# A change to a kernel

A Trainium2 kernel in raw Bass. Each change is traced through the code before it is run; then its result is given, and at the end why.

## The inputs

From the reference program:

~~~python
kernel_name = 'mk_conv_seq_d2_conv_nchw1024_62cbb2'
~~~

The reference program's inputs, by name, type and shape:

~~~text
x: float32 [64, 1024, 14, 14]
L0_conv_w1: float32 [256, 1024, 1, 1]
L0_conv_b1: float32 [256]
L0_conv_g1: float32 [256]
L0_conv_be1: float32 [256]
L0_conv_w2: float32 [256, 256, 3, 3]
L0_conv_b2: float32 [256]
L0_conv_g2: float32 [256]
L0_conv_be2: float32 [256]
L0_conv_w3: float32 [1024, 256, 1, 1]
L0_conv_b3: float32 [1024]
L0_conv_g3: float32 [1024]
L0_conv_be3: float32 [1024]
L0_conv_residual_scale: float32 [1]
L1_conv_w1: float32 [64, 128, 144]
L1_conv_b1: float32 [8192]
L1_conv_w2: float32 [64, 16, 128]
L1_conv_b2: float32 [1024]
~~~

## The kernel

This version passes the check below. Parts that the changes do not touch are left out, as marked.

~~~python
from contextlib import ExitStack
import numpy as np
import concourse.bass as bass
from concourse import mybir
F32 = mybir.dt.float32
F32R = mybir.dt.float32r
ACT = mybir.ActivationFunctionType
ALU = mybir.AluOpType
P = 128
N_IMG, C_IN, H, W = 64, 1024, 14, 14
C_MID = 256
PAIRS = N_IMG // 2
COLS = 2 * H * W
T = N_IMG * H * W
PAD = 2 * (H + 2) * (W + 2)
KT = C_IN // P
MT = C_MID // P
BODIES = PAIRS // 2
TAPS = [(r, c) for r in (-1, 0, 1) for c in (-1, 0, 1)]
BN_EPS = 1e-5
GROUPS, GC, HID = 64, 16, 128
SHIFTS = [(0, 0)] + [t for t in TAPS if t != (0, 0)]
PASSES = 4
WPP = GROUPS // PASSES
WT = 3
OCT = 8
LAG = 6
BANKS = 4
HB = 8
QUARTER = P // 4
W_STAGES = (0, 2, 6, 10, 14)
W_STEPS = W_STAGES[-1]
def group_of(k):
    return pow(9, -1, GROUPS) * k % GROUPS
def shift_of(k, tile):
    s = (9 * group_of(k) * GC) // C_IN
    return s + 1 if tile and k // OCT + 1 == KT else s
PARAMS = {}
_at = 0
for _name, _n in (("b1", MT), ("g1", MT), ("be1", MT), ("b2", MT), ("g2", MT), ("be2", MT),
                  ("b3", KT), ("g3", KT), ("be3", KT), ("rs", 1), ("hid_b", GROUPS), ("out_b", KT)):
    PARAMS[_name] = (_at, _at + _n)
    _at += _n
N_PARAMS = _at
def build(nc, x, w1, w2, w3, wmain, wside, wout_a, wout_b, params, out):
    y3 = nc.dram_tensor("y3_spill", [C_IN, T], F32).ap()
    x_t = x.rearrange("(t p) n -> p t n", p=P)
    y3_t = y3.rearrange("(t p) n -> p t n", p=P)
    out_t = out.rearrange("(t p) n -> p t n", p=P)
    with ExitStack() as ctx:
        par = ctx.enter_context(nc.sbuf_tensor("par", [P, N_PARAMS], F32))
        coef = ctx.enter_context(nc.sbuf_tensor("coef", [P, KT, 2], F32))
        mv = ctx.enter_context(nc.sbuf_tensor("mv", [P, KT, 2], F32))
        tmp = ctx.enter_context(nc.sbuf_tensor("tmp", [P, 4, KT], F32))
        sp = ctx.enter_context(nc.sbuf_tensor("sp", [P, 8], F32))
        par_in = ctx.enter_context(nc.semaphore("par_in"))
        def pv(name):
            a, b = PARAMS[name]
            return par[:, a:b]
        with ExitStack() as mid:
            y = mid.enter_context(nc.sbuf_tensor("y", [P, MT, T], F32))
            stats = mid.enter_context(nc.sbuf_tensor("stats", [P, MT, PAIRS, 6], F32))
            conv1(nc, x_t, w1, y, stats, par, params, par_in, pv, sp)
            conv2(nc, w2, y, stats, mv, tmp, coef, pv)
            conv3(nc, w3, y, stats, mv, tmp, coef, pv, y3_t)
        layer1(nc, x, x_t, y3, y3_t, out_t, wmain, wside, wout_a, wout_b, mv, tmp, coef, pv, sp)
def split(nc, dve, hi, lo, v, done, count):
    nc.vector.tensor_copy(hi, v).then_inc(done, 1)
    dve.wait_ge(done, count + 1)
    nc.vector.tensor_tensor(lo, v, hi.bitcast(F32), ALU.subtract).then_inc(done, 1)
    return count + 2
def bn_coefficients(nc, dve, step, count, scale, shift, mv, tmp, b, g, be, n, sqrt_in, sqrt_out, by=None):
    def then(ins):
        nonlocal count
        count += 1
        ins.then_inc(step, 1)
        dve.wait_ge(step, count)
    mean, var = mv[:, 0:n, 0], mv[:, 0:n, 1]
    v, r, e, m = (tmp[:, i, 0:n] for i in range(4))
    then(nc.vector.tensor_tensor(m, mean, b, ALU.add))
    nc.vector.tensor_scalar(v, var, BN_EPS, None, ALU.add).then_inc(sqrt_in, 1)
    dve.wait_ge(sqrt_out, 1)
    then(nc.vector.reciprocal(r, r))
    then(nc.vector.tensor_tensor(e, v, r, ALU.mult))
    then(nc.vector.tensor_tensor(e, e, r, ALU.mult))
    then(nc.vector.tensor_scalar(e, e, -0.5, 1.5, ALU.mult, ALU.add))
    then(nc.vector.tensor_tensor(r, r, e, ALU.mult))
    then(nc.vector.tensor_tensor(scale, r, g, ALU.mult))
    then(nc.vector.tensor_tensor(m, b, m, ALU.subtract))
    then(nc.vector.tensor_tensor(m, m, scale, ALU.mult))
    then(nc.vector.tensor_tensor(shift, m, be, ALU.add))
    if by is not None:
        then(nc.vector.tensor_scalar(scale, scale, by, None, ALU.mult))
        then(nc.vector.tensor_scalar(shift, shift, by, None, ALU.mult))
    return count
# ... lines 96 to 99 left out
def conv1(nc, x_t, w1, y, stats, par, params, par_in, pv, sp):
    with ExitStack() as c:
        sb = lambda name, shape, dt: c.enter_context(nc.sbuf_tensor(name, shape, dt))
        sem = lambda name: c.enter_context(nc.semaphore(name))
# ... lines 104 to 109 left out
        ps = c.enter_context(nc.psum_tensor("a_ps", [P, 4, 512], F32))
# ... lines 111 to 118 left out
        def _(sync):
            sync.dma_start(w_f[:, :, :], w1.rearrange("(t p) m -> p t m", p=P)).then_inc(w_in, 16)
            def load(n, s):
                sync.dma_start(x_f[:, s, :, :], x_t[:, :, bass.ds(n * COLS, COLS)]).then_inc(x_in[s], 16)
            for s in range(2):
                load(s, s)
            sync.dma_start(par[:, :], params).then_inc(par_in, 16)
            def body(i, last):
                for s in range(2):
                    if not last:
                        sync.wait_ge(lo_done, i * 2 + s + 1)
                        load(i * 2 + s + 2, s)
            over_bodies(sync, body)
            sync.wait_ge(par_in, 16)
        @block.scalar
        def _(act):
            def hi(s, uses):
                act.wait_ge(x_in[s], uses * 16)
                nc.scalar.activation(x_hi[:, s, :, :], x_f[:, s, :, :], ACT.Copy).then_inc(hi_done, 1)
            for s in range(2):
                hi(s, 1)
            softplus_act(nc, act, sp, sp_step, sp_exp, sp_ln)
            def body(i, last):
                for s in range(2):
                    for m in range(MT):
                        act.wait_ge(conv_done, i * 4 + 2 * s + m + 1)
                        nc.scalar.activation(y[:, m, bass.ds((i * 2 + s) * COLS, COLS)], ps[:, 2 * s + m, 0:COLS],
                                             ACT.Copy).then_inc(y_done, 1)
                    if not last:
                        hi(s, i + 2)
            over_bodies(act, body)
        @block.vector
        def _(dve):
            dve.wait_ge(w_in, 16)
            split(nc, dve, w_hi[:, :, :], w_lo[:, :, :], w_f[:, :, :], w_split, 0)
            def lo(s, n):
                dve.wait_ge(hi_done, n + 1)
                nc.vector.tensor_tensor(x_lo[:, s, :, :], x_f[:, s, :, :], x_hi[:, s, :, :].bitcast(F32),
                                        ALU.subtract).then_inc(lo_done, 1)
            for s in range(2):
                lo(s, s)
            dve.wait_ge(par_in, 16)
            softplus_dve(nc, dve, sp, pv("rs"), sp_step, sp_exp, sp_ln)
            def body(i, last):
                for s in range(2):
                    for m in range(MT):
                        dve.wait_ge(y_done, i * 4 + 2 * s + m + 1)
                        nc.vector.bn_stats(stats[:, m, bass.ds(i * 2 + s, 1), :].rearrange("p a b -> p (a b)"),
                                           y[:, m, bass.ds((i * 2 + s) * COLS, COLS)])
                    if not last:
                        lo(s, i * 2 + s + 2)
            over_bodies(dve, body)
        @block.tensor
        def _(pe):
            pe.wait_ge(w_split, 2)
            def body(i, last):
                for s in range(2):
                    pe.wait_ge(lo_done, i * 2 + s + 1)
                    for m in range(MT):
                        steps = [(w, v, k) for k in range(KT) for w, v in ((w_hi, x_hi), (w_lo, x_hi), (w_hi, x_lo))]
                        for at, (w, v, k) in enumerate(steps):
                            last_mm = nc.tensor.matmul(ps[:, 2 * s + m, 0:COLS], w[:, k, m * P:(m + 1) * P],
                                                       v[:, s, k, :], start=at == 0, stop=at == len(steps) - 1)
                        last_mm.then_inc(conv_done, 1)
            over_bodies(pe, body)
def conv2(nc, w2, y, stats, mv, tmp, coef, pv):
# ... lines 185 to 187 left out
    with ExitStack() as c:
        sb = lambda name, shape, dt: c.enter_context(nc.sbuf_tensor(name, shape, dt))
        sem = lambda name: c.enter_context(nc.semaphore(name))
# ... lines 191 to 201 left out
        bank = [[c.enter_context(nc.psum_tensor(f"b_m{f}{m}", [P, 512], F32)) for m in range(MT)] for f in range(4)]
        w_in = [sem(f"b_w_in{k}") for k in range(MT)]
        w_step, pads_done = sem("b_w_step"), sem("b_pads_done")
# ... lines 205 to 215 left out
        def _(sync):
            w2_t = w2.rearrange("(t p) (a b) m -> p t a b m", p=P, a=3)
            for k in range(MT):
                sync.dma_start(w_f[k], w2_t[:, k, :, :, :]).then_inc(w_in[k], 16)
            for k in range(MT):
                sync.wait_ge(w_in[k], 16)
        @block.gpsimd
        def _(pool):
            nc.gpsimd.memset(z[:, :], 0.0).then_inc(pads_done, 1)
            z_rows = z[:, :].rearrange("p (i h w) -> p i h w", h=H + 2, w=W + 2)
            row = lambda a: z_rows[:, :, a:a + H - 1:2, :]
            v_rows = v_f[:, :, :].rearrange("p k (i h w) -> p (k i) h w", i=4, w=W + 2)
            def transform(u):
                pool.wait_ge(z_done, u + 1)
                for f, (a, b, op) in enumerate(((0, 2, ALU.subtract), (1, 2, ALU.add), (2, 1, ALU.subtract),
                                                (1, 3, ALU.subtract))):
                    if f or not (isinstance(u, int) and u == 0):
                        pool.wait_ge(lo_done, u * 4 + f)
                    nc.gpsimd.tensor_tensor(v_rows, row(a), row(b), op).then_inc(v_done, 1)
            transform(0)
            with pool.Fori(1, units) as u:
                transform(u)
        @block.scalar
        def _(act):
            act.wait_ge(sqrt_in, 1)
            nc.scalar.activation(tmp[:, 1, 0:MT], tmp[:, 0, 0:MT], ACT.Sqrt).then_inc(sqrt_out, 1)
            act.wait_ge(bn_done, 1)
            act.wait_ge(pads_done, 1)
            def relu(u):
                for k in range(MT):
                    src = y[:, k, bass.ds(u * 2 * COLS, 2 * COLS)].rearrange("p (i h w) -> p i h w", h=H, w=W)
                    dst = z[:, :].rearrange("p (k i h w) -> p k i h w", k=MT, h=H + 2, w=W + 2)
                    ins = nc.scalar.activation(dst[:, k, :, 1:1 + H, 1:1 + W], src, ACT.Relu, bias=coef[:, k, 1:2],
                                               scale=coef[:, k, 0:1])
                ins.then_inc(z_done, 1)
            def hi(u, f):
                act.wait_ge(v_done, u * 4 + f + 1)
                nc.scalar.activation(v_hi[:, f, :, :], v_f[:, :, :], ACT.Copy).then_inc(hi_done, 1)
            relu(0)
            for f in range(4):
                hi(0, f)
            def unit(u, last):
                if not last:
                    act.wait_ge(v_done, u * 4 + 4)
                    relu(u + 1)
                for f in range(4):
                    act.wait_ge(mm_done, u * 4 + f + 1)
                    if f == 2:
                        for m in range(MT):
                            nc.scalar.activation(m2_f[:, m, :], bank[2][m][:, 0:COLS], ACT.Copy).then_inc(m2_done, 1)
                    if not last:
                        hi(u + 1, f)
            over_units(act, unit)
# ... lines 269 to 283 left out
            def then(ins):
                nonlocal count
                count += 1
                ins.then_inc(w_step, 1)
                dve.wait_ge(w_step, count)
# ... lines 289 to 338 left out
        @block.tensor
        def _(pe):
            ready = (2 * MT, 4 * MT + 8 * MT - 2 * MT, 12 * MT, 12 * MT)
            def unit(u, last):
                for f in range(4):
                    if isinstance(u, int) and u == 0:
                        pe.wait_ge(w_step, ready[f])
                    elif f == 0:
                        pe.wait_ge(even_done, u * 2)
                    pe.wait_ge(lo_done, u * 4 + f + 1)
                    for m in range(MT):
                        steps = [(w, v, k, b) for k in range(MT) for b in range(3)
                                 for w, v in ((w_hi, v_hi), (w_lo, v_hi), (w_hi, v_lo))]
                        for at, (w, v, k, b) in enumerate(steps):
                            rhs = v[:, f, k, :].rearrange("p (r w) -> p r w", w=W + 2)[:, :, b:b + W]
                            ins = nc.tensor.matmul(bank[f][m][:, 0:COLS], w[:, k, f, b, m * P:(m + 1) * P], rhs,
                                                   start=at == 0, stop=at == len(steps) - 1)
                    ins.then_inc(mm_done, 1)
            over_units(pe, unit)
def inner(v, r=0, c=0):
    return v.rearrange("p (i h w) -> p i h w", i=2, h=H + 2)[:, :, 1 + r:1 + r + H, 1 + c:1 + c + W]
def rows(v):
    return v.rearrange("p (i h w) -> p i h w", i=2, h=H)
def softplus_dve(nc, dve, sp, rs, step, exp_done, ln_done):
    col = lambda i: sp[:, i:i + 1]
    n = [0]
    def then(ins):
        n[0] += 1
        ins.then_inc(step, 1)
        dve.wait_ge(step, n[0])
    then(nc.vector.tensor_scalar(col(1), rs, -1.0, None, ALU.mult))
# ... lines 370 to 381 left out
    then(nc.vector.tensor_tensor(col(0), col(0), col(4), ALU.add))
def softplus_act(nc, act, sp, step, exp_done, ln_done):
    act.wait_ge(step, 2)
    nc.scalar.activation(sp[:, 2:3], sp[:, 1:2], ACT.Exp).then_inc(exp_done, 1)
    act.wait_ge(step, 3)
    nc.scalar.activation(sp[:, 4:5], sp[:, 3:4], ACT.Ln).then_inc(ln_done, 1)
def conv3(nc, w3, y, stats, mv, tmp, coef, pv, y3_t):
    with ExitStack() as c:
        sb = lambda name, shape, dt: c.enter_context(nc.sbuf_tensor(name, shape, dt))
        sem = lambda name: c.enter_context(nc.semaphore(name))
# ... lines 392 to 399 left out
        ps = c.enter_context(nc.psum_tensor("c_ps", [P, 8, 512], F32))
# ... lines 401 to 408 left out
        def _(sync):
            sync.dma_start(w_f[:, :, :], w3.rearrange("(t p) m -> p t m", p=P)).then_inc(w_in, 16)
            def body(i, last):
                for s in range(2):
                    sync.wait_ge(y_done, (i * 2 + s + 1) * KT)
                    sync.dma_start(y3_t[:, :, bass.ds((i * 2 + s) * COLS, COLS)], y3s[:, s, :, :])\
                        .then_inc(stored[s], 16)
            over_bodies(sync, body)
            for s in range(2):
                sync.wait_ge(stored[s], BODIES * 16)
        @block.scalar
        def _(act):
            act.wait_ge(sqrt_in, 1)
            nc.scalar.activation(tmp[:, 1, 0:MT], tmp[:, 0, 0:MT], ACT.Sqrt).then_inc(sqrt_out, 1)
            act.wait_ge(bn_done, 1)
            def z(n, s):
                for m in range(MT):
                    src = y[:, m, bass.ds(n * COLS, COLS)]
                    sc, sh = coef[:, m, 0:1], coef[:, m, 1:2]
                    nc.scalar.activation(z_f[:, s, m, :], src, ACT.Relu, bias=sh, scale=sc)
                    nc.scalar.activation(z_hi[:, s, m, :], src, ACT.Relu, bias=sh, scale=sc).then_inc(z_done, 1)
            for s in range(2):
                z(s, s)
            def body(i, first, last):
                for s in range(2):
                    if not first:
                        act.wait_ge(stored[s], i * 16)
                    for m in range(KT):
                        act.wait_ge(conv_done, (i * 2 + s) * KT + m + 1)
                        nc.scalar.activation(y3s[:, s, m, :], ps[:, 4 * s + m % 4, 0:COLS],
                                             ACT.Copy).then_inc(y_done, 1)
                    if not last:
                        z(i * 2 + s + 2, s)
            body(0, True, False)
            with act.Fori(1, BODIES - 1) as i:
                body(i, False, False)
            body(BODIES - 1, False, True)
        @block.vector
        def _(dve):
            step = 0
            for m in range(MT):
                nc.vector.bn_aggr(mv[:, m, :], stats[:, m, :, :].rearrange("p a b -> p (a b)")).then_inc(bn_step, 1)
                step += 1
            dve.wait_ge(bn_step, step)
            step = bn_coefficients(nc, dve, bn_step, step, coef[:, 0:MT, 0], coef[:, 0:MT, 1], mv, tmp,
                                   pv("b2"), pv("g2"), pv("be2"), MT, sqrt_in, sqrt_out)
            nc.vector.memset(tmp[:, 2, 0:1], 0.0).then_inc(bn_done, 1)
            dve.wait_ge(w_in, 16)
            split(nc, dve, w_hi[:, :, :], w_lo[:, :, :], w_f[:, :, :], w_split, 0)
            def lo(n, s):
                dve.wait_ge(z_done, n * 2 + MT)
                nc.vector.tensor_tensor(z_lo[:, s, :, :], z_f[:, s, :, :], z_hi[:, s, :, :].bitcast(F32),
                                        ALU.subtract).then_inc(lo_done, 1)
            for s in range(2):
                lo(s, s)
            def body(i, last):
                for s in range(2):
                    for m in range(KT):
                        dve.wait_ge(y_done, (i * 2 + s) * KT + m + 1)
                        nc.vector.bn_stats(stats3[:, m, bass.ds(i * 2 + s, 1), :].rearrange("p a b -> p (a b)"),
                                           y3s[:, s, m, :])
                    if not last:
                        lo(i * 2 + s + 2, s)
            over_bodies(dve, body)
            nc.vector.memset(tmp[:, 3, 0:1], 0.0).then_inc(bn_step, 1)
            dve.wait_ge(bn_step, step + 1)
            for m in range(KT):
                nc.vector.bn_aggr(mv[:, m, :], stats3[:, m, :, :].rearrange("p a b -> p (a b)")).then_inc(agg, 1)
        @block.tensor
        def _(pe):
            pe.wait_ge(w_split, 2)
            def body(i, last):
                for s in range(2):
                    pe.wait_ge(lo_done, i * 2 + s + 1)
                    for m in range(KT):
                        if m >= 4:
                            pe.wait_ge(y_done, (i * 2 + s) * KT + m - 3)
                        steps = [(w, v, k) for k in range(MT) for w, v in ((w_hi, z_hi), (w_lo, z_hi), (w_hi, z_lo))]
                        for at, (w, v, k) in enumerate(steps):
                            last_mm = nc.tensor.matmul(ps[:, 4 * s + m % 4, 0:COLS], w[:, k, m * P:(m + 1) * P],
                                                       v[:, s, k, :], start=at == 0, stop=at == len(steps) - 1)
                        last_mm.then_inc(conv_done, 1)
            over_bodies(pe, body)
def diagonal(a, c, n, start):
    length, stride = a.shape[1], P - GC
    if c == KT - 1:
        parts = ((0, KT // 2, GC * c), (KT // 2, KT // 2, GC * c + KT // 2 * stride))
    else:
        parts = ((0, KT - 1 - c, P * (c + 1) + stride), (KT - 1 - c, c + 1, GC * c))
    for q, count, row in parts:
        first = a[row:row + 1, bass.ds(start, n)]
        yield q * GC, count * GC, bass.AP(a.tensor, first.offset, [[stride * length, count], [length, GC], [1, n]])
def later(at, d):
    p, i, s = at
    i, s = (i + 1, s) if d == 2 else (i + s, 1 - s)
    if isinstance(i, int) and i == BODIES:
        p, i = p + 1, 0
    return (p, i, s) if p < PASSES else None
def before(at):
    p, i, s = at
    if s:
        return p, i, 0
    if isinstance(i, int) and i == 0:
        return (p - 1, BODIES - 1, 1) if p else None
    return p, i - 1, 1
def over_steps(engine, step):
    for p in range(PASSES):
        for s in range(2):
            step((p, 0, s))
        with engine.Fori(1, BODIES - 1) as i:
            for s in range(2):
                step((p, i, s))
        for s in range(2):
            step((p, BODIES - 1, s))
def layer1(nc, x, x_t, y3, y3_t, out_t, wmain, wside, wout_a, wout_b, mv, tmp, coef, pv, sp):
    coef_dram = nc.dram_tensor("coef_spill", [C_IN, 2], F32).ap()
    with ExitStack() as c:
        sb = lambda name, shape, dt: c.enter_context(nc.sbuf_tensor(name, shape, dt))
        sem = lambda name: c.enter_context(nc.semaphore(name))
        bank = lambda name: c.enter_context(nc.psum_tensor(name, [P, 512], F32))
        coef_sk = sb("d_coef_sk", [P, KT, 2], F32)
        w_raw = sb("d_w_raw", [P, WPP * P], F32)
        w_main_hi, w_main_lo, w_side, w_side_lo, w_out = (
            [sb(f"d_w_{name}{s}", [P, n, P], F32R) for s in range(2)]
            for name, n in (("main_hi", WPP), ("main_lo", WPP), ("side", WPP), ("side_lo", WPP // 2), ("out", WPP)))
        x_win = sb("d_x_win", [P, 2, WT, COLS], F32)
        y_win = sb("d_y_win", [P, 2, WT, COLS], F32)
        x_res = sb("d_x_res", [P, 2, 2, COLS], F32)
        y_res = sb("d_y_res", [P, 2, 2, COLS], F32)
        v_hi = sb("d_v_hi", [P, 2, WT, PAD], F32R)
        v_lo = sb("d_v_lo", [P, 2, WT, PAD], F32R)
        low = sb("d_low", [P, 2, 2, PAD], F32R)
        upp = sb("d_upp", [P, 2, 2, PAD], F32R)
        low3 = sb("d_low3", [P, 2, 2, PAD], F32R)
        upp3 = sb("d_upp3", [P, 2, 2, PAD], F32R)
        h_f = sb("d_h", [P, BANKS, COLS], F32)
        h_hi = sb("d_h_hi", [P, HB, COLS], F32R)
        h_lo = sb("d_h_lo", [P, HB, COLS], F32R)
        part = sb("d_part", [P, 2, COLS], F32)
        res = sb("d_res", [P, 4, COLS], F32)
        hid = [bank(f"d_hid{b}") for b in range(BANKS)]
        acc = [[bank(f"d_acc{oo}{h}") for h in range(2)] for oo in range(2)]
        raw_in, w_step, pads_done = sem("d_raw_in"), sem("d_w_step"), sem("d_pads_done")
        sk_in, bn_step, sqrt_in, sqrt_out, bn_done = (
            sem(f"d_{n}") for n in ("sk_in", "bn_step", "sqrt_in", "sqrt_out", "bn_done"))
        win_in, res_in, low_in, upp_in, low3_in, upp3_in = (
            [sem(f"d_{n}_in{s}") for s in range(2)] for n in ("win", "res", "low", "upp", "low3", "upp3"))
        win_sum, win_relu, win_lo = sem("d_win_sum"), sem("d_win_relu"), sem("d_win_lo")
        res_sum, res_relu = sem("d_res_sum"), sem("d_res_relu")
        first_done, h_done, hi_done, lo_done = (
            sem(f"d_{n}") for n in ("first_done", "h_done", "hi_done", "lo_done"))
        oct_done, part_done, comb_done, fin_done = (
# ... lines 561 to 567 left out
        def _(sync):
            def load_window(at):
                p, _, s = at
                third = (2 * p + 2) % KT
                cols = bass.ds(pair(at) * COLS, COLS)
                for dst, src in ((x_win, x_t), (y_win, y3_t)):
                    sync.dma_start(dst[:, s, 0:2, :], src[:, 2 * p:2 * p + 2, cols]).then_inc(win_in[s], 16)
                    sync.dma_start(dst[:, s, 2, :], src[:, third, cols]).then_inc(win_in[s], 16)
            def load_residual(at):
                p, _, s = at
                for oo in range(2):
                    for dst, src in ((x_res, x), (y_res, y3)):
                        for first, count, pattern in diagonal(src, 2 * p + oo, COLS, pair(at) * COLS):
                            sync.dma_start(dst[first:first + count, s, oo, :], pattern).then_inc(res_in[s], 16)
            def load_stacks(at):
                s = at[2]
                sync.wait_ge(win_lo, (number(at) + 1) * WT)
                for dst, done, row, t, parts in ((low3, low3_in, 0, 1, (v_hi, v_hi, v_lo)),
                                                 (low, low_in, 0, 1, (v_hi, v_lo)),
                                                 (upp, upp_in, P // 2, 0, (v_hi, v_lo)),
                                                 (upp3, upp3_in, P - QUARTER, 0, (v_hi, v_hi, v_lo))):
                    size = QUARTER if len(parts) == 3 else P // 2
                    for n, src in enumerate(parts):
                        sync.dma_start(dst[n * size:(n + 1) * size, s, :, :].bitcast(F32),
                                       src[row:row + size, s, t:t + 2, :].bitcast(F32)).then_inc(done[s], 16)
            def load_raw(p, stage):
                if p or stage:
                    sync.wait_ge(w_step, W_STEPS * p + W_STAGES[stage])
                if stage < 2:
                    src = (wmain, wside)[stage]
                    sync.dma_start(w_raw[:, :], src[:, p * WPP * P:(p + 1) * WPP * P]).then_inc(raw_in, 16)
                else:
                    first = (p * WPP + (stage - 2) * OCT) * P
                    for n, src in enumerate((wout_a, wout_b)):
                        sync.dma_start(w_raw[:, n * OCT * P:(n + 1) * OCT * P], src[:, first:first + OCT * P])\
                            .then_inc(raw_in, 16)
            def store(at, oo):
                o = 2 * at[2] + oo
                sync.wait_ge(fin_done, number(at) * 2 + oo + 1)
                sync.dma_start(out_t[:, 2 * at[0] + oo, bass.ds(pair(at) * COLS, COLS)], res[:, o, :])\
                    .then_inc(stored[o], 16)
            load_window((0, 0, 0))
            load_raw(0, 0)
            load_raw(0, 1)
            load_stacks((0, 0, 0))
            load_raw(0, 2)
            load_window((0, 0, 1))
            load_raw(0, 3)
            load_residual((0, 0, 0))
            sync.wait_ge(bn_done, 1)
            sync.dma_start(coef_dram.rearrange("(t p) a -> p t a", p=P), coef[:, :, :]).then_inc(stored[3], 16)
            sync.wait_ge(stored[3], 16)
            for tile in range(KT):
                for first, count, pattern in diagonal(coef_dram, tile, 2, 0):
                    sync.dma_start(coef_sk[first:first + count, tile, :], pattern).then_inc(sk_in, 16)
            def step(at):
                p, i, s = at
                prepare = isinstance(i, int) and p + 1 < PASSES
                if prepare and i == 0:
                    load_raw(p + 1, s)
                if (then := later(at, 2)) is not None:
                    sync.wait_ge(win_lo, (number(at) + 1) * WT)
                    load_window(then)
                then = later(at, 1)
                if then is not None:
                    load_stacks(then)
                if (prev := before(at)) is not None:
                    store(prev, 1)
                if then is not None:
                    load_residual(then)
                store(at, 0)
                if prepare and (i, s) in ((0, 1), (BODIES - 1, 0)):
                    load_raw(p + 1, 3 - s)
            over_steps(sync, step)
            store((PASSES - 1, BODIES - 1, 1), 1)
            for o in range(4):
                sync.wait_ge(stored[o], 16 * (PASSES * BODIES + (o == 3)))
        @block.gpsimd
        def _(pool):
            nc.gpsimd.memset(v_hi[:, :, :, :].bitcast(F32), 0.0).then_inc(pads_done, 1)
            nc.gpsimd.memset(v_lo[:, :, :, :].bitcast(F32), 0.0).then_inc(pads_done, 1)
            def window_lo(at, t):
                s = at[2]
                pool.wait_ge(win_relu, number(at) * WT + t + 1)
                nc.gpsimd.tensor_tensor(inner(v_lo[:, s, t, :]), rows(x_win[:, s, t, :]),
                                        inner(v_hi[:, s, t, :]).bitcast(F32), ALU.subtract).then_inc(win_lo, 1)
            def finish(at, oo):
                o = 2 * at[2] + oo
                pool.wait_ge(comb_done, number(at) * 2 + oo + 1)
                pool.wait_ge(res_relu, number(at) * 2 + oo + 1)
                nc.gpsimd.tensor_tensor(res[:, o, :], res[:, o, :], x_res[:, at[2], oo, :],
                                        ALU.add).then_inc(fin_done, 1)
            for t in range(WT):
                window_lo((0, 0, 0), t)
            def step(at):
                if (then := later(at, 1)) is not None:
                    for t in range(WT):
                        window_lo(then, t)
                if (prev := before(at)) is not None:
                    finish(prev, 1)
                finish(at, 0)
            over_steps(pool, step)
            finish((PASSES - 1, BODIES - 1, 1), 1)
        @block.scalar
        def _(act):
            act.wait_ge(sqrt_in, 1)
            nc.scalar.activation(tmp[:, 1, :], tmp[:, 0, :], ACT.Sqrt).then_inc(sqrt_out, 1)
            act.wait_ge(bn_done, 1)
            act.wait_ge(pads_done, 2)
            def window_tile(at, t):
                p, _, s = at
                shift = coef[:, (2 * p + t) % KT, 1:2]
                act.wait_ge(win_sum, number(at) * WT + t + 1)
                nc.scalar.activation(inner(v_hi[:, s, t, :]), rows(y_win[:, s, t, :]), ACT.Relu, bias=shift)
                nc.scalar.activation(x_win[:, s, t, :], y_win[:, s, t, :], ACT.Relu, bias=shift).then_inc(win_relu, 1)
# ... lines 683 to 687 left out
            def move_low_parts(at, oo):
                act.wait_ge(oct_done, number(at) * 2 + oo + 1)
                nc.scalar.activation(part[P // 2:P, oo, :], acc[oo][0][0:P // 2, 0:COLS], ACT.Copy)
                nc.scalar.activation(part[0:P // 2, oo, :], acc[oo][1][P // 2:P, 0:COLS], ACT.Copy)\
                    .then_inc(part_done, 1)
            for t in range(WT):
                window_tile((0, 0, 0), t)
            def step(at):
                p = at[0]
                hb = pv("hid_b")
                for g in range(WPP):
                    k, b = p * WPP + g, g % BANKS
                    act.wait_ge(first_done, number(at) * WPP + g + 1)
                    if g >= BANKS or before(at) is not None:
                        act.wait_ge(lo_done, number(at) * (WPP // 2) + g // 2 - BANKS // 2 + 1)
                    nc.scalar.activation(h_f[:, b, :], hid[b][:, 0:COLS], ACT.Relu,
                                         bias=hb[:, k:k + 1]).then_inc(h_done, 1)
                    if g in (0, 1, 2) and (then := later(at, 1)) is not None:
                        window_tile(then, g)
                    if g in (9, 11):
                        residual_tile(at, g // 2 - 4)
                    if g == 5 and (prev := before(at)) is not None:
                        move_low_parts(prev, 1)
                    if g == 13:
                        move_low_parts(at, 0)
            over_steps(act, step)
            move_low_parts((PASSES - 1, BODIES - 1, 1), 1)
        @block.vector
        def _(dve):
            for tile in (low3, upp3):
                nc.vector.memset(tile[3 * QUARTER:P, :, :, :].bitcast(F32), 0.0)
            bn_coefficients(nc, dve, bn_step, 0, coef[:, :, 0], coef[:, :, 1], mv, tmp, pv("b3"), pv("g3"),
                            pv("be3"), KT, sqrt_in, sqrt_out, by=sp[:, 0:1])
            nc.vector.memset(sp[:, 7:8], 0.0).then_inc(bn_done, 1)
            dve.wait_ge(pads_done, 2)
            def window_sum(at, t):
                p, _, s = at
                dve.wait_ge(win_in[s], fills(at) * 64)
                nc.vector.scalar_tensor_tensor(y_win[:, s, t, :], y_win[:, s, t, :], coef[:, (2 * p + t) % KT, 0:1],
                                               x_win[:, s, t, :], op0=ALU.mult, op1=ALU.add).then_inc(win_sum, 1)
            def residual_sum(at, oo):
                p, _, s = at
                dve.wait_ge(res_in[s], fills(at) * 128)
                nc.vector.scalar_tensor_tensor(y_res[:, s, oo, :], y_res[:, s, oo, :],
                                               coef_sk[:, 2 * p + oo, 0:1], x_res[:, s, oo, :],
                                               op0=ALU.mult, op1=ALU.add).then_inc(res_sum, 1)
            def combine(at, oo):
                p, _, s = at
                o = 2 * s + oo
                dve.wait_ge(part_done, number(at) * 2 + oo + 1)
                if o == 3:
                    dve.wait_ge(stored[o], fills(at) * 16)
                elif not (isinstance(at[1], int) and p == at[1] == 0):
                    dve.wait_ge(stored[o], fills(at) * 16 - 16)
                for half, h in ((slice(P // 2, P), 0), (slice(0, P // 2), 1)):
                    ins = nc.vector.scalar_tensor_tensor(
                        res[half, o, :], acc[oo][h][half, 0:COLS], pv("out_b")[half, 2 * p + oo:2 * p + oo + 1],
                        part[half, oo, :], op0=ALU.add, op1=ALU.add)
                ins.then_inc(comb_done, 1)
            def weights(p, stage):
                b, count = p % 2, W_STEPS * p + W_STAGES[stage]
                raw = w_raw[:, :].rearrange("p (g m) -> p g m", m=P)
                octets = lambda a: a.rearrange("p (o j) m -> p o j m", o=2)
                dve.wait_ge(raw_in, 96 * p + (16, 32, 64, 96)[stage])
                def then(ins):
                    nonlocal count
                    count += 1
                    ins.then_inc(w_step, 1)
                    dve.wait_ge(w_step, count)
                if stage == 0:
                    then(nc.vector.tensor_copy(w_main_hi[b][:, :, :], raw))
                    then(nc.vector.tensor_tensor(w_main_lo[b][:, :, :], raw, w_main_hi[b][:, :, :].bitcast(F32),
                                                 ALU.subtract))
                elif stage == 1:
                    then(nc.vector.tensor_copy(w_side[b][:, :, :], raw))
                    hi, half = octets(w_side[b][:, :, :]), slice(2, 6)
                    then(nc.vector.tensor_tensor(octets(w_side_lo[b][:, :, :]), octets(raw)[:, :, half, :],
                                                 hi[:, :, half, :].bitcast(F32), ALU.subtract))
                    second = slice(QUARTER, 2 * QUARTER)
                    for js in (slice(0, 2), slice(6, 8)):
                        then(nc.vector.tensor_tensor(hi[second, :, js, :], octets(raw)[second, :, js, :],
                                                     hi[second, :, js, :].bitcast(F32), ALU.subtract))
                else:
                    w = w_out[b][:, (stage - 2) * OCT:(stage - 1) * OCT, :]
                    raw_a, raw_b = raw[:, 0:OCT, :], raw[:, OCT:2 * OCT, :]
                    then(nc.vector.tensor_copy(w, raw_b))
                    then(nc.vector.tensor_tensor(raw_b, raw_b, w.bitcast(F32), ALU.subtract))
                    then(nc.vector.tensor_copy(w, raw_a))
                    then(nc.vector.tensor_tensor(w, w.bitcast(F32), raw_b, ALU.add))
            for t in range(WT):
                window_sum((0, 0, 0), t)
            for stage in range(4):
                weights(0, stage)
            for t in range(WT):
                window_sum((0, 0, 1), t)
            dve.wait_ge(sk_in, 2 * KT * 16)
            def step(at):
                p, i, s = at
                for g in range(0, WPP, 2):
                    b, f = g % HB, g % BANKS
                    count = number(at) * (WPP // 2) + g // 2 + 1
                    dve.wait_ge(h_done, number(at) * WPP + g + 2)
                    nc.vector.tensor_copy(h_hi[:, b:b + 2, :], h_f[:, f:f + 2, :]).then_inc(hi_done, 1)
                    if g == 6 and (prev := before(at)) is not None:
                        combine(prev, 1)
                    if g == 8:
                        residual_sum(at, 0)
                        residual_sum(at, 1)
                    if g in (10, 12, 14) and (then := later(at, 2)) is not None:
                        window_sum(then, g // 2 - 5)
                    if g == 14:
                        combine(at, 0)
                    if isinstance(i, int) and p + 1 < PASSES and g == 12:
                        weights(p + 1, s if i == 0 else 2 + s)
                    dve.wait_ge(hi_done, count)
                    nc.vector.tensor_tensor(h_lo[:, b:b + 2, :], h_f[:, f:f + 2, :],
                                            h_hi[:, b:b + 2, :].bitcast(F32), ALU.subtract).then_inc(lo_done, 1)
            over_steps(dve, step)
            combine((PASSES - 1, BODIES - 1, 1), 1)
        @block.tensor
        def _(pe):
            def first_product(at, g):
                p, i, s = at
                b, k = p % 2, p * WPP + g
                oo, j = divmod(g, OCT)
                quarter = j in (0, 1, 6, 7)
                if g == 0:
                    if isinstance(i, int) and (i, s) == (0, 0):
                        pe.wait_ge(w_step, W_STEPS * p + W_STAGES[2])
                    pe.wait_ge(win_lo, (number(at) + 1) * WT)
                if g in (0, 2, 4, 6):
                    pe.wait_ge((low3_in, low_in, upp_in, upp3_in)[g // 2][s], fills(at) * (48 if quarter else 32))
                if g >= BANKS or before(at) is not None:
                    pe.wait_ge(h_done, number(at) * WPP + g - BANKS + 1)
                if j < OCT // 2:
                    main, side, main_tile, side_tile = oo, low3 if quarter else low, 0, 1
                else:
                    main, side, main_tile, side_tile = oo + 1, upp3 if quarter else upp, 1, 0
                at_main, at_side = (SHIFTS[shift_of(k, t)] for t in (main_tile, side_tile))
                products = [(w_main_hi, g, v_hi[:, s, main, :], at_main), (w_main_lo, g, v_hi[:, s, main, :], at_main),
                            (w_main_hi, g, v_lo[:, s, main, :], at_main), (w_side, g, side[:, s, oo, :], at_side)]
                if not quarter:
                    products.append((w_side_lo, 4 * oo + j - 2, side[:, s, oo, :], at_side))
                for n, (w, at_w, v, shift) in enumerate(products):
                    ins = nc.tensor.matmul(hid[g % BANKS][:, 0:COLS], w[b][:, at_w, :], inner(v, *shift),
                                           start=n == 0, stop=n == len(products) - 1)
                ins.then_inc(first_done, 1)
            def second_product(at, g):
                p = at[0]
                oo, j = divmod(g, OCT)
                if j == 0 and isinstance(at[1], int) and at[1] == at[2] == 0:
                    pe.wait_ge(w_step, W_STEPS * p + W_STAGES[3 + oo])
                pe.wait_ge(lo_done, number(at) * (WPP // 2) + g // 2 + 1)
                h, q = divmod(j, OCT // 2)
                for n, v in enumerate((h_hi, h_lo)):
                    ins = nc.tensor.matmul(acc[oo][h][:, 0:COLS], w_out[p % 2][:, g, :], v[:, g % HB, :],
                                           start=q == n == 0, stop=q == OCT // 2 - 1 and n == 1)
                if j == OCT - 1:
                    ins.then_inc(oct_done, 1)
            for g in range(LAG):
                first_product((0, 0, 0), g)
            def step(at):
                for g in range(0, WPP, 2):
                    for g1 in (g + LAG, g + LAG + 1):
                        if g1 < WPP:
                            first_product(at, g1)
                        elif (then := later(at, 1)) is not None:
                            first_product(then, g1 - WPP)
                    second_product(at, g)
                    second_product(at, g + 1)
# ... lines 858 to 880 left out
def kernel(x, L0_conv_w1, L0_conv_b1, L0_conv_g1, L0_conv_be1, L0_conv_w2, L0_conv_b2, L0_conv_g2, L0_conv_be2,
# ... lines 882 to 885 left out
    wmain, wside, wout_a, wout_b, out_b = window_weights(np.asarray(L1_conv_w1), np.asarray(L1_conv_w2),
                                                         np.asarray(L1_conv_b2))
# ... lines 888 to 902 left out
    args = [nc.dram_tensor(name, a.shape, mybir.dt.from_np(a.dtype), kind="ExternalInput").ap()
            for name, a in arrays.items()]
    out = nc.dram_tensor("out_dram", [C_IN, T], F32, kind="ExternalOutput").ap()
# ... lines 906 to 914 left out
~~~

## The check

Each version is built for the chip and then run in the instruction-level simulator with its race detector on. The run must end, and the outputs must be finite and agree with the reference within bounds. A version can fail by a data race, a semaphore race, a deadlock, NaN or inf, wrong values, a read of memory that it has not written, or a refusal by the build. The simulator fills memory that was never written with NaN and refuses most reads of bytes that still belong to an earlier tile.

## Change 1, to the kernel above

~~~diff
--- before.py
+++ after.py
@@ -28,8 +28,9 @@
 BANKS = 4
 HB = 8
 QUARTER = P // 4
-W_STAGES = (0, 2, 6, 10, 14)
-W_STEPS = W_STAGES[-1]
+W_AT = (0, 4, 8, 12)
+STAGES = 4
+STEPS = 4
 def group_of(k):
     return pow(9, -1, GROUPS) * k % GROUPS
 def shift_of(k, tile):
@@ -63,7 +64,7 @@
             conv1(nc, x_t, w1, y, stats, par, params, par_in, pv, sp)
             conv2(nc, w2, y, stats, mv, tmp, coef, pv)
             conv3(nc, w3, y, stats, mv, tmp, coef, pv, y3_t)
-        layer1(nc, x, x_t, y3, y3_t, out_t, wmain, wside, wout_a, wout_b, mv, tmp, coef, pv, sp)
+        layer1(nc, x, x_t, y3, y3_t, out_t, (wmain, wside, wout_a, wout_b), mv, tmp, coef, pv, sp)
 def split(nc, dve, hi, lo, v, done, count):
     nc.vector.tensor_copy(hi, v).then_inc(done, 1)
     dve.wait_ge(done, count + 1)
@@ -520,21 +521,24 @@
                 step((p, i, s))
         for s in range(2):
             step((p, BODIES - 1, s))
-def layer1(nc, x, x_t, y3, y3_t, out_t, wmain, wside, wout_a, wout_b, mv, tmp, coef, pv, sp):
+def layer1(nc, x, x_t, y3, y3_t, out_t, sources, mv, tmp, coef, pv, sp):
     coef_dram = nc.dram_tensor("coef_spill", [C_IN, 2], F32).ap()
     with ExitStack() as c:
         sb = lambda name, shape, dt: c.enter_context(nc.sbuf_tensor(name, shape, dt))
         sem = lambda name: c.enter_context(nc.semaphore(name))
         bank = lambda name: c.enter_context(nc.psum_tensor(name, [P, 512], F32))
         coef_sk = sb("d_coef_sk", [P, KT, 2], F32)
-        w_raw = sb("d_w_raw", [P, WPP * P], F32)
+        w_raw = sb("d_w_raw", [P, WPP, P], F32)
         w_main_hi, w_main_lo, w_side, w_side_lo, w_out = (
             [sb(f"d_w_{name}{s}", [P, n, P], F32R) for s in range(2)]
             for name, n in (("main_hi", WPP), ("main_lo", WPP), ("side", WPP), ("side_lo", WPP // 2), ("out", WPP)))
         x_win = sb("d_x_win", [P, 2, WT, COLS], F32)
         y_win = sb("d_y_win", [P, 2, WT, COLS], F32)
-        x_res = sb("d_x_res", [P, 2, 2, COLS], F32)
-        y_res = sb("d_y_res", [P, 2, 2, COLS], F32)
+        xy_res = sb("d_xy_res", [P, 2 * 4 * COLS], F32)
+        x_res, y_res = (xy_res[:, n * 4 * COLS:(n + 1) * 4 * COLS].rearrange("p (s o n) -> p s o n", s=2, o=2)
+                        for n in range(2))
+        raw_at = lambda p, stage: (xy_res[:, 0:WPP * P].rearrange("p (g m) -> p g m", m=P) if p == 0 and stage % 2
+                                   else w_raw[:, :, :])
         v_hi = sb("d_v_hi", [P, 2, WT, PAD], F32R)
         v_lo = sb("d_v_lo", [P, 2, WT, PAD], F32R)
         low = sb("d_low", [P, 2, 2, PAD], F32R)
@@ -548,7 +552,8 @@
         res = sb("d_res", [P, 4, COLS], F32)
         hid = [bank(f"d_hid{b}") for b in range(BANKS)]
         acc = [[bank(f"d_acc{oo}{h}") for h in range(2)] for oo in range(2)]
-        raw_in, w_step, pads_done = sem("d_raw_in"), sem("d_w_step"), sem("d_pads_done")
+        raw_in, w_step, pads_done, zeros_done = (
+            sem(f"d_{n}") for n in ("raw_in", "w_step", "pads_done", "zeros_done"))
         sk_in, bn_step, sqrt_in, sqrt_out, bn_done = (
             sem(f"d_{n}") for n in ("sk_in", "bn_step", "sqrt_in", "sqrt_out", "bn_done"))
         win_in, res_in, low_in, upp_in, low3_in, upp3_in = (
@@ -591,16 +596,19 @@
                         sync.dma_start(dst[n * size:(n + 1) * size, s, :, :].bitcast(F32),
                                        src[row:row + size, s, t:t + 2, :].bitcast(F32)).then_inc(done[s], 16)
             def load_raw(p, stage):
-                if p or stage:
-                    sync.wait_ge(w_step, W_STEPS * p + W_STAGES[stage])
+                dst = raw_at(p, stage)
+                used = (p * STAGES + stage) * STEPS if p else (stage - 1) * STEPS
+                if used > 0:
+                    sync.wait_ge(w_step, used)
                 if stage < 2:
-                    src = (wmain, wside)[stage]
-                    sync.dma_start(w_raw[:, :], src[:, p * WPP * P:(p + 1) * WPP * P]).then_inc(raw_in, 16)
+                    parts = ((dst, sources[stage], p * WPP),)
                 else:
-                    first = (p * WPP + (stage - 2) * OCT) * P
-                    for n, src in enumerate((wout_a, wout_b)):
-                        sync.dma_start(w_raw[:, n * OCT * P:(n + 1) * OCT * P], src[:, first:first + OCT * P])\
-                            .then_inc(raw_in, 16)
+                    parts = ((dst[:, n * OCT:(n + 1) * OCT, :], sources[2 + n], p * WPP + (stage - 2) * OCT)
+                             for n in range(2))
+                for to, src, first in parts:
+                    n = to.shape[1]
+                    sync.dma_start(to, src[:, first * P:(first + n) * P].rearrange("p (g m) -> p g m", m=P))\
+                        .then_inc(raw_in, 16)
             def store(at, oo):
                 o = 2 * at[2] + oo
                 sync.wait_ge(fin_done, number(at) * 2 + oo + 1)
@@ -613,13 +621,14 @@
             load_raw(0, 2)
             load_window((0, 0, 1))
             load_raw(0, 3)
-            load_residual((0, 0, 0))
             sync.wait_ge(bn_done, 1)
             sync.dma_start(coef_dram.rearrange("(t p) a -> p t a", p=P), coef[:, :, :]).then_inc(stored[3], 16)
             sync.wait_ge(stored[3], 16)
             for tile in range(KT):
                 for first, count, pattern in diagonal(coef_dram, tile, 2, 0):
                     sync.dma_start(coef_sk[first:first + count, tile, :], pattern).then_inc(sk_in, 16)
+            sync.wait_ge(w_step, STAGES * STEPS)
+            load_residual((0, 0, 0))
             def step(at):
                 p, i, s = at
                 prepare = isinstance(i, int) and p + 1 < PASSES
@@ -659,6 +668,8 @@
                                         ALU.add).then_inc(fin_done, 1)
             for t in range(WT):
                 window_lo((0, 0, 0), t)
+            for tile in (low3, upp3):
+                nc.gpsimd.memset(tile[3 * QUARTER:P, :, :, :].bitcast(F32), 0.0).then_inc(zeros_done, 1)
             def step(at):
                 if (then := later(at, 1)) is not None:
                     for t in range(WT):
@@ -714,8 +725,6 @@
             move_low_parts((PASSES - 1, BODIES - 1, 1), 1)
         @block.vector
         def _(dve):
-            for tile in (low3, upp3):
-                nc.vector.memset(tile[3 * QUARTER:P, :, :, :].bitcast(F32), 0.0)
             bn_coefficients(nc, dve, bn_step, 0, coef[:, :, 0], coef[:, :, 1], mv, tmp, pv("b3"), pv("g3"),
                             pv("be3"), KT, sqrt_in, sqrt_out, by=sp[:, 0:1])
             nc.vector.memset(sp[:, 7:8], 0.0).then_inc(bn_done, 1)
@@ -744,40 +753,46 @@
                         res[half, o, :], acc[oo][h][half, 0:COLS], pv("out_b")[half, 2 * p + oo:2 * p + oo + 1],
                         part[half, oo, :], op0=ALU.add, op1=ALU.add)
                 ins.then_inc(comb_done, 1)
-            def weights(p, stage):
-                b, count = p % 2, W_STEPS * p + W_STAGES[stage]
-                raw = w_raw[:, :].rearrange("p (g m) -> p g m", m=P)
+            def weights(p, stage, n):
+                b, count = p % 2, (p * STAGES + stage) * STEPS + n
+                raw = raw_at(p, stage)
                 octets = lambda a: a.rearrange("p (o j) m -> p o j m", o=2)
-                dve.wait_ge(raw_in, 96 * p + (16, 32, 64, 96)[stage])
-                def then(ins):
-                    nonlocal count
-                    count += 1
-                    ins.then_inc(w_step, 1)
+                if count:
                     dve.wait_ge(w_step, count)
+                if n == 0:
+                    dve.wait_ge(raw_in, 16 * (6 * p + (1, 2, 4, 6)[stage]))
                 if stage == 0:
-                    then(nc.vector.tensor_copy(w_main_hi[b][:, :, :], raw))
-                    then(nc.vector.tensor_tensor(w_main_lo[b][:, :, :], raw, w_main_hi[b][:, :, :].bitcast(F32),
-                                                 ALU.subtract))
+                    half = slice(n // 2 * OCT, (n // 2 + 1) * OCT)
+                    raw, hi, lo = raw[:, half, :], w_main_hi[b][:, half, :], w_main_lo[b][:, half, :]
+                    if n % 2 == 0:
+                        ins = nc.vector.tensor_copy(hi, raw)
+                    else:
+                        ins = nc.vector.tensor_tensor(lo, raw, hi.bitcast(F32), ALU.subtract)
+                elif stage == 1 and n == 0:
+                    ins = nc.vector.tensor_copy(w_side[b][:, :, :], raw)
                 elif stage == 1:
-                    then(nc.vector.tensor_copy(w_side[b][:, :, :], raw))
-                    hi, half = octets(w_side[b][:, :, :]), slice(2, 6)
-                    then(nc.vector.tensor_tensor(octets(w_side_lo[b][:, :, :]), octets(raw)[:, :, half, :],
-                                                 hi[:, :, half, :].bitcast(F32), ALU.subtract))
-                    second = slice(QUARTER, 2 * QUARTER)
-                    for js in (slice(0, 2), slice(6, 8)):
-                        then(nc.vector.tensor_tensor(hi[second, :, js, :], octets(raw)[second, :, js, :],
-                                                     hi[second, :, js, :].bitcast(F32), ALU.subtract))
+                    hi, js = octets(w_side[b][:, :, :]), (slice(2, 6), slice(0, 2), slice(6, 8))[n - 1]
+                    rows = slice(0, P) if n == 1 else slice(QUARTER, 2 * QUARTER)
+                    lo = octets(w_side_lo[b][:, :, :]) if n == 1 else hi[rows, :, js, :]
+                    ins = nc.vector.tensor_tensor(lo, octets(raw)[rows, :, js, :], hi[rows, :, js, :].bitcast(F32),
+                                                  ALU.subtract)
                 else:
                     w = w_out[b][:, (stage - 2) * OCT:(stage - 1) * OCT, :]
                     raw_a, raw_b = raw[:, 0:OCT, :], raw[:, OCT:2 * OCT, :]
-                    then(nc.vector.tensor_copy(w, raw_b))
-                    then(nc.vector.tensor_tensor(raw_b, raw_b, w.bitcast(F32), ALU.subtract))
-                    then(nc.vector.tensor_copy(w, raw_a))
-                    then(nc.vector.tensor_tensor(w, w.bitcast(F32), raw_b, ALU.add))
+                    if n == 0:
+                        ins = nc.vector.tensor_copy(w, raw_b)
+                    elif n == 1:
+                        ins = nc.vector.tensor_tensor(raw_b, raw_b, w.bitcast(F32), ALU.subtract)
+                    elif n == 2:
+                        ins = nc.vector.tensor_copy(w, raw_a)
+                    else:
+                        ins = nc.vector.tensor_tensor(w, w.bitcast(F32), raw_b, ALU.add)
+                ins.then_inc(w_step, 1)
             for t in range(WT):
                 window_sum((0, 0, 0), t)
-            for stage in range(4):
-                weights(0, stage)
+            for stage in range(STAGES):
+                for n in range(STEPS):
+                    weights(0, stage, n)
             for t in range(WT):
                 window_sum((0, 0, 1), t)
             dve.wait_ge(sk_in, 2 * KT * 16)
@@ -797,8 +812,8 @@
                         window_sum(then, g // 2 - 5)
                     if g == 14:
                         combine(at, 0)
-                    if isinstance(i, int) and p + 1 < PASSES and g == 12:
-                        weights(p + 1, s if i == 0 else 2 + s)
+                    if isinstance(i, int) and p + 1 < PASSES and g in W_AT:
+                        weights(p + 1, s if i == 0 else 2 + s, W_AT.index(g))
                     dve.wait_ge(hi_done, count)
                     nc.vector.tensor_tensor(h_lo[:, b:b + 2, :], h_f[:, f:f + 2, :],
                                             h_hi[:, b:b + 2, :].bitcast(F32), ALU.subtract).then_inc(lo_done, 1)
@@ -813,8 +828,10 @@
                 quarter = j in (0, 1, 6, 7)
                 if g == 0:
                     if isinstance(i, int) and (i, s) == (0, 0):
-                        pe.wait_ge(w_step, W_STEPS * p + W_STAGES[2])
+                        pe.wait_ge(w_step, (p * STAGES + 2) * STEPS)
                     pe.wait_ge(win_lo, (number(at) + 1) * WT)
+                if g in (0, 6) and before(at) is None:
+                    pe.wait_ge(zeros_done, 1 if g == 0 else 2)
                 if g in (0, 2, 4, 6):
                     pe.wait_ge((low3_in, low_in, upp_in, upp3_in)[g // 2][s], fills(at) * (48 if quarter else 32))
                 if g >= BANKS or before(at) is not None:
@@ -836,7 +853,7 @@
                 p = at[0]
                 oo, j = divmod(g, OCT)
                 if j == 0 and isinstance(at[1], int) and at[1] == at[2] == 0:
-                    pe.wait_ge(w_step, W_STEPS * p + W_STAGES[3 + oo])
+                    pe.wait_ge(w_step, (p * STAGES + 3 + oo) * STEPS)
                 pe.wait_ge(lo_done, number(at) * (WPP // 2) + g // 2 + 1)
                 h, q = divmod(j, OCT // 2)
                 for n, v in enumerate((h_hi, h_lo)):
~~~

### Trace

1. The hunks in order.
- Constants: `W_STAGES`/`W_STEPS` become `W_AT = (0, 4, 8, 12)`, `STAGES = 4`, `STEPS = 4`.
- The `layer1` signature: four weight sources become `sources`.
- Buffers: `w_raw` becomes [P, 16, 128]. `x_res`, `y_res` become views of `xy_res`. `raw_at` picks `xy_res` for pass 0, stages 1 and 3, else `w_raw`.
- Semaphores: `zeros_done` is new. `raw_in` stays a single semaphore.
- `load_raw`: new wait value `used`, new destination.
- Sync prologue: `load_residual((0, 0, 0))` moves behind `wait_ge(w_step, 16)`.
- Pool: memsets of `low3`, `upp3` partitions 96 to 127 move here from Vector.
- `weights(p, stage, n)`: one instruction per call, at g = 0, 4, 8, 12.
- Tensor: new `w_step` values, a wait on `zeros_done`.

2. Shapes and space. `COLS` = 392, so `xy_res` has 3136 fp32 per partition, 12544 bytes. The old `x_res` plus `y_res` were 2·1568 = 3136, so there is no growth. A raw stage needs 16·128 = 2048 elements, inside 3136. The x view covers 0 to 1567 and the y view 1568 to 3135, so raw bytes overlap all of x and 480 elements of y.

3. Does a residual load overwrite raw weights still in use? The first residual load follows `sync.wait_ge(w_step, STAGES * STEPS)` = 16. The sixteenth increment belongs to stage 3, n = 3, the last reader of `xy_res` as raw. Later residual loads come after it on sync. From p = 1 on, `raw_at` returns `w_raw`. Closed by that wait.

4. Does a raw load overwrite a raw buffer in use? Pass 0 values of `used`:
- stage 0: -4, no wait, `w_raw`.
- stage 1: 0, no wait, `xy_res`.
- stage 2: 4, `w_raw`, after the four steps of stage 0.
- stage 3: 8, `xy_res`, after stage 1.
For p = 1, stage 0 waits 16, stage 1 waits 20, stage 2 waits 24, stage 3 waits 28. Each is the end of the preceding stage. The bytes are protected against overwriting.

5. Are the increments of `raw_in` still told apart? Vector waits `dve.wait_ge(raw_in, 16 * (6 * p + (1, 2, 4, 6)[stage]))`, in pass 0: 16, 32, 64, 96. In the previous code `load_raw(0, 1)` waited `w_step >= 2`. The second step of stage 0 itself came after `raw_in >= 16`, so the first DMA was fully landed before the second was issued.

6. Now the sync queue runs `load_window((0, 0, 0))`, `load_raw(0, 0)`, `load_raw(0, 1)`. Neither raw load has a wait. Both end in `.then_inc(raw_in, 16)`, so both are in flight together and up to 32 units of increment are pending. Vector's stage 0, n = 0 waits only `raw_in >= 16`, then `tensor_copy(hi, raw)` reads `w_raw[:, 0:8, :]`.

7. Does their common queue order the two completions? The Trainium skill's page "DMA: Bandwidth & Descriptors" says that completion is not FIFO per issuing engine, and that two DMAs in flight sharing one semaphore can let a wait pass before the first has fully landed. Each DMA gives sixteen +1 writes from engines that finish independently. For example, 10 engines of the `wmain` load and 6 of the `wside` load make 16 while six shares of `w_raw` are still missing.

8. Does some other Vector wait happen to cover the landing? Before `weights(0, 0, 0)` Vector waits on `pads_done` and `win_in[0]` at 64. Neither is incremented by a raw load. `if count:` skips the `w_step` wait at count 0. Nothing closes the suspicion: different increments can meet the wait at 16.

9. The same pattern continues. `load_raw(0, 2)` waits `w_step >= 4`, which rests only on `raw_in >= 16`, so the stage 1 load may be unfinished when stage 2's two DMAs start. Vector's wait at 32 then has up to four loads contributing. `load_raw(0, 3)` waits `w_step >= 8`, which rests on 32, so the wait at 64 can mix in stage 3's increments. The wait at 96 is the full total and is sound.

10. Passes 1 to 3. `load_raw(1, 0)` waits 16, after `raw_in >= 96`. The next load waits 20, after Vector saw 112. One stage at a time is in flight, and stages 2 and 3 are waited on as the sum of their two DMAs. The fault is confined to pass 0's prologue.

11. Deadlock in the prologue? `load_stacks((0, 0, 0))` needs `win_lo` 3, served by Vector's window sums, Scalar's relu and Pool. Vector needs `raw_in` 64 for stage 2, issued after `w_step` 4, and 96 for stage 3, issued after `w_step` 8. `sk_in` DMAs are issued before sync waits for 16, and Vector reaches 16 without `sk_in`. No cycle.

12. Deadlock in the steps? Vector at (0, 0, 1), g = 0 waits `raw_in` 128 (6+2 = 8 loads). Sync issues that load at the start of its own step (0, 0, 1), after `store((0, 0, 0), 0)`, which needs `comb_done` 1 from Vector's g = 14 of the previous step. That is already past. Stage 3's load at the end of (15, 0) likewise needs only g = 12 and g = 14 of that step. No cycle among the printed lines; `residual_tile` is left out.

13. Weight buffers written earlier now. At (p, 0, 0), g = 0, Vector overwrites `w_main_hi[(p + 1) % 2]`, last read by pass p-1. Vector has just waited `h_done` for g = 1 of the new pass, which follows `first_done` for it, and matmuls complete in program order. Closed by `dve.wait_ge(h_done, number(at) * WPP + g + 2)`.

14. The step bookkeeping. Each stage has four calls, each incrementing `w_step` by one and waiting for its `count` first, so same-engine reads follow their writes. Stage 1 rows for n = 2, 3 are 32 to 63, as before. Tensor waits 8 for the first product, 12 and 16 for the two output halves: stages 0 and 1, then 2, then 3. Consistent.

15. The zeros. Sync writes partitions 0 to 95 of `low3` and `upp3`, Pool 96 to 127, disjoint. Tensor waits `zeros_done` 1 before low3 at g = 0 and 2 before upp3 at g = 6. Both memsets run on the same partitions of the same Pool cores, SBUF only. Closed by those waits.

16. Weighing. Operands are legal, space is unchanged, and buffer reuse is ordered. The one fault is `raw_in`: two independent DMAs are in flight while Vector waits for 16. It exists on the first raw wait regardless of timing, though stale bytes in `hi` depend on the schedule. It also leaves the copy from `w_raw` unordered with its load, but the root that a detector meets at the wait is the ambiguous increment. The forecast is a semaphore race on `d_raw_in` in the prologue.

Verdict before the run: it fails with a semaphore race (chance of passing: 10 in 100).

### Result

The version failed with a semaphore race.

~~~text
SemaphoreRace: DVE (I-6178) waits for semaphore $142 d_raw_in >= 16, which can be met by SP (I-2189) (incremented it to 16) and also by SP (I-2190) (incremented it to 32): on hardware the wait may pass after either.
~~~

## Trying a fix

Step 6 found this fault. I-2189 and I-2190 are the unwaited `load_raw(0, 0)` and `load_raw(0, 1)`, the increments to 16 and 32; I-6178 is Vector's `raw_in` wait at 16. Each raw buffer needs its own completion count, which also closes step 9's mixed waits at 32 and 64.

~~~diff
--- before.py
+++ after.py
@@ -553,6 +553,6 @@
         hid = [bank(f"d_hid{b}") for b in range(BANKS)]
         acc = [[bank(f"d_acc{oo}{h}") for h in range(2)] for oo in range(2)]
-        raw_in, w_step, pads_done, zeros_done = (
-            sem(f"d_{n}") for n in ("raw_in", "w_step", "pads_done", "zeros_done"))
+        raw_in = [sem(f"d_raw_in{n}") for n in range(2)]
+        w_step, pads_done, zeros_done = (sem(f"d_{n}") for n in ("w_step", "pads_done", "zeros_done"))
         sk_in, bn_step, sqrt_in, sqrt_out, bn_done = (
             sem(f"d_{n}") for n in ("sk_in", "bn_step", "sqrt_in", "sqrt_out", "bn_done"))
@@ -609,5 +609,5 @@
                     n = to.shape[1]
                     sync.dma_start(to, src[:, first * P:(first + n) * P].rearrange("p (g m) -> p g m", m=P))\
-                        .then_inc(raw_in, 16)
+                        .then_inc(raw_in[stage % 2], 16)
             def store(at, oo):
                 o = 2 * at[2] + oo
@@ -761,5 +761,5 @@
                     dve.wait_ge(w_step, count)
                 if n == 0:
-                    dve.wait_ge(raw_in, 16 * (6 * p + (1, 2, 4, 6)[stage]))
+                    dve.wait_ge(raw_in[stage % 2], 16 * (3 * p + (1, 1, 3, 3)[stage]))
                 if stage == 0:
                     half = slice(n // 2 * OCT, (n // 2 + 1) * OCT)
~~~

Even stages count 16 and 48, odd stages 16 and 48, plus 48 a pass. In pass 0 stage 2 issues after `w_step` 4 and stage 3 after 8, each behind its semaphore's wait at 16; later passes load one stage at a time. Both loads still overlap. The patch adds one semaphore and no SBUF. The remaining risk is a second fault in the moved memsets, the `xy_res` reuse or left-out lines; the printed waits appear to order them. Chance of passing: 91 in 100.

The patched version failed with a data race.

~~~text
RaceCondition: Serialization hazard (Pool instruction with Q7 core 6 writing SBUF partitions 96-111 then Pool instruction with Q7 core 0 writing SBUF partitions 96-111): the earlier instruction is Pool instruction #75 and engine Pool is only synchronized with Pool instructions through #72 when the current instruction issues; two Q7 cores both reading, or both writing, the same 16 SBUF partitions at the same time can corrupt data and hang the Pool engine (seen on trn2 hardware). Make the Pool engine wait for the earlier instruction's completion before it issues the current one.
Earlier instruction:
I-3406 :  PL TensorTensor wait:S[d_win_relu]>=3 out=[dt.float32r@d_v_lo_set+1041:[[3072, 128], [256, 2], [16, 14], [1, 14]]] in=[dt.float32@d_x_win_set+784:[[2352, 128], [1, 392]], dt.float32@d_v_hi_set+1041:[[3072, 128], [256, 2], [16, 14], [1, 14]]] op=AluOpType.subtract  update:S[d_win_lo]++1
[cut]
~~~

### A second try, on top of the first

The first fault is gone: the `d_raw_in` message no longer appears, and a fault that it hid now shows. I-3406, Pool's #75 with `d_win_relu` >= 3, is `window_lo((0, 0, 0), 2)`. It starts at partition 0, so core 6 writes 96-111. The printed next Pool instruction, the moved `low3` memset, starts at 96, so its core 0 writes 96-111. Program order does not join the cores, and Pool is synchronized only through #72; the rest is cut. Step 15 compared only the two memsets. Pool must wait for its three `win_lo` increments. The same slip follows: `window_lo((0, 0, 1), 0)` returns to start partition 0 after the memsets, so both `zeros_done` increments need a wait too. Between the memsets the cores match.

~~~diff
--- before.py
+++ after.py
@@ -669,6 +669,8 @@
             for t in range(WT):
                 window_lo((0, 0, 0), t)
+            pool.wait_ge(win_lo, WT)
             for tile in (low3, upp3):
                 nc.gpsimd.memset(tile[3 * QUARTER:P, :, :, :].bitcast(F32), 0.0).then_inc(zeros_done, 1)
+            pool.wait_ge(zeros_done, 2)
             def step(at):
                 if (then := later(at, 1)) is not None:
~~~

The first wait joins all three subtractions before the core mapping changes, and the second joins both memsets before it changes back. Later printed Pool operands all start at partition 0. Both waits need only earlier Pool instructions, whose own producers wait on neither memset, so no cycle appears. No space or semaphore is added. A further fault behind this one, in the reused `xy_res` or in left-out lines, remains possible but looks unlikely. Chance of passing: 91 in 100.

The patched version passed the check.

The run confirms the combined patch in the simulator; it was not run on a chip. It cures both faults: each raw wait equals its semaphore's issued total, and Pool waits wherever the start partition changes. Between window 0, the memsets and window 1, Pool's overlap is given up. No run tested the `zeros_done` wait alone. The first try's "the printed waits appear to order them" was false for the moved memsets: none joined them to the `window_lo` before them, and none joined the `upp3` memset to the one after. The second try's "both `zeros_done` increments need a wait too" says too much. The `low3` memset was already ordered before `window_lo((0, 0, 1), 0)`: Tensor waits for `zeros_done` 1 before the first product, Scalar waits for `first_done` 1 before it makes `win_relu` 4, and Pool waits for `win_relu` 4. Only the `upp3` memset needed the new wait for 2.

## Why change 1 failed

Two faults decide this case.

The first rule is in the first message, and the Trainium skill's DMA page agrees: a count below the total of two DMAs in flight on one semaphore can be met before either has fully landed. In the kernel before the change, `load_raw(0, 1)` waited for `w_step` 2. Vector reached that only after `raw_in` 16, so the first load had landed. On a chip, `tensor_copy(hi, raw)` could read `w_raw` before it is filled. Not run.

The second rule is in the second message: two Q7 cores writing the same 16 partitions at the same time can corrupt data and hang the Pool engine, so Pool must wait for completion between them. The cores are counted from the operand's start partition, and program order does not join them. Before the change, these memsets ran on Vector, and the printed Pool instructions of `layer1` all started at partition 0, so each core kept its own partitions.

The trace in hindsight. The forecast was right about the first message. Steps 6 to 8 decided it, and the run bears them out for the wait at 16. The mixed waits at 32 and 64 in step 9 follow from the code; no run reported them.

The last sentence of step 4, "The bytes are protected against overwriting", claims too much for pass 0. `w_step` 4 and 8 show that Vector's reads are done, but they rest on the mixed waits at 16 and 32, so the earlier load into the same buffer may still be landing when the next one starts. "Buffer reuse is ordered" in step 16 is false for the same reason.

Step 15 missed the second fault, so "The one fault is `raw_in`" in step 16 is false. Its "Closed by those waits" covers Tensor and the two memsets, which do use matching cores. It leaves out `window_lo`, which starts at partition 0 while the memsets start at 96. The second run reported the hazard before the memsets; the one of the `upp3` memset against `window_lo((0, 0, 1), 0)` follows from the same rule. The patched version waits at both places. Step 12 leans on the left-out `residual_tile`, and says so.

To carry over. When a change adds a second staging buffer and drops the wait between two DMA loads, check, for every wait on their shared completion semaphore, that each increment it does not count is ordered after the wait or after the increments it counts; otherwise give each buffer its own semaphore and recount, or put an ordering wait back.
